# A change to a kernel

A Trainium2 kernel in Tile for eight cores. Each change is traced through the code before it is run; then its result is given, and at the end why.

## The inputs

From the reference program:

~~~python
kernel_name = 'mk_conv_seq_d2_conv_nchw64_1021e3'
~~~

The reference program's inputs, by name, type and shape, before any split over the cores:

~~~text
x: bfloat16 [16, 64, 64, 64]
L0_conv_conv_w1: bfloat16 [64, 64, 3, 3]
L0_conv_conv_b1: bfloat16 [64]
L0_conv_conv_w2: bfloat16 [64, 64, 3, 3]
L0_conv_conv_b2: bfloat16 [64]
L0_conv_in_proj_w: bfloat16 [64, 256]
L0_conv_conv1d_w: bfloat16 [128, 1, 4]
L0_conv_conv1d_b: bfloat16 [128]
L0_conv_x_proj_w: bfloat16 [128, 36]
L0_conv_dt_proj_w: bfloat16 [4, 128]
L0_conv_dt_proj_b: bfloat16 [128]
L0_conv_A_log: bfloat16 [128, 16]
L0_conv_D: bfloat16 [128]
L0_conv_out_proj_w: bfloat16 [128, 64]
L1_conv_w_cam: bfloat16 [64, 64]
L1_conv_w_q: bfloat16 [32, 64]
L1_conv_w_k: bfloat16 [32, 64]
L1_conv_w_v: bfloat16 [64, 64]
L1_conv_w_bn: bfloat16 [64, 128]
~~~

## The kernel

This version passes the check below.

~~~python
import concourse.bass as bass
import concourse.tile as tile
from concourse import mybir
from concourse.masks import make_identity
F32 = mybir.dt.float32
I32 = mybir.dt.int32
BF = mybir.dt.bfloat16
AF = mybir.ActivationFunctionType
ALU = mybir.AluOpType
AX = mybir.AxisListType
T = 1024
CHUNKS = (((0, 1024), (1024, 1024), (2048, 1024), (3072, 1024)),
          ((0, 1024), (1024, 1024), (2048, 1024), (3072, 512), (3584, 512)))
NS = 16
PIECES = ((0, 4), (4, 7), (7, 8))
def input_shard_spec():
    return {"x": (("core_a", "core_b", "hbm"), None, None, None)}
def kernel(tc, ins, outs):
    nc = tc.nc
    out = outs[0]
    with tc.sbuf_pool(name="sb", bufs=1) as sb, tc.psum_pool(name="ps", bufs=1) as ps:
        K(tc, nc, ins, out, sb, ps).run()
class Im:
    pass
class InOrder:
    def __init__(self, tc, eng):
        self.tc, self.eng = tc, eng
    def __getattr__(self, name):
        f = getattr(self.eng, name)
        def g(*a, **k):
            return self.tc.keep_in_program_order(f(*a, **k))
        return g
class Engines:
    def __init__(self, tc, nc):
        self.dram_tensor = nc.dram_tensor
        for e in ("tensor", "vector", "scalar", "gpsimd", "sync"):
            setattr(self, e, InOrder(tc, getattr(nc, e)))
class K:
    def __init__(self, tc, nc, ins, out, sb, ps):
        self.tc, self.nc, self.ins, self.out, self.sb, self.ps = tc, Engines(tc, nc), ins, out, sb, ps
        self.raw = nc
        self.pw = {k[8:]: v for k, v in ins.items() if k.startswith("L0_conv_")}
        self.aw = {k[8:]: v for k, v in ins.items() if k.startswith("L1_conv_")}
        self.n = 0
    def t(self, shape, dt, tag, bufs=1):
        self.n += 1
        return (self.scan if tag in ("da", "dl", "db", "h", "br", "cr") else self.sb).tile(shape, dt, name=f"{tag}_{self.n}", tag=tag, bufs=bufs)
    def big(self):
        self.n += 1
        return self.ps.tile([128, 1024], F32, name=f"big_{self.n}", tag="big", bufs=2)
    def yb(self):
        self.n += 1
        return self.ps.tile([128, 1024], F32, name=f"y_{self.n}", tag="y", bufs=1)
    def mm(self, shape=(128, 512), dt=F32):
        self.n += 1
        tag = "av" if self.swap else "m"
        return self.ps.tile(list(shape), dt, name=f"m_{self.n}", tag=tag, bufs=1)
    def av(self):
        self.n += 1
        if self.late and self.mp is not None:
            self.job_evac()
        self.swap = self.late and not self.swap
        for f in self.pend.pop(self.swap, []):
            f()
        tag = "m" if self.swap else "av"
        return self.ps.tile([128, 512], F32, name=f"av_{self.n}", tag=tag, bufs=1)
    def job(self, pe, evac, eng="v", first=True):
        self.mq[0 if first else 1].append((pe, evac, eng))
    def job_evac(self, eng="va"):
        if self.mp is not None and self.mp[2] in eng:
            ev, x, _ = self.mp
            self.mp = None
            ev(x)
            return True
        return False
    def job_start(self):
        if self.mp is None:
            for q in self.mq:
                if q:
                    pe, ev, e = q.pop(0)
                    self.mp = (ev, pe(), e)
                    return
    def later(self, d, f):
        assert d > 0
        self.misc.setdefault(self.hs + d, []).append(f)
    def run_misc(self):
        for f in self.misc.pop(self.hs, []):
            f()
        self.job_evac()
    def run(self):
        self.misc, self.hs = {}, 0
        scan_pool = self.tc.sbuf_pool(name="scan", bufs=1)
        self.scan = scan_pool.__enter__()
        self.hold, self.inflight, self.block = False, 0, False
        self.tail, self.sends, self.swap, self.late = False, [], False, False
        self.pend = {}
        self.mq, self.mp = ([], []), None
        self.groups, self.units, self.cur_av, self.acc_ev = [], [], None, None
        self.t_dve = self.t_act = 0.0
        z = self.t([128, 512], BF, "P", 3)
        nc0 = self.nc
        nc0.vector.memset(z[:], 0.0)
        pz = self.yb()
        def warm(n):
            for _ in range(n):
                nc0.tensor.matmul(pz[:, 0:512], z[:, 0:128], z[:], start=True, stop=True)
        warm(7)
        self.weights()
        self.conv_alloc()
        self.conv_weights(1, lambda: warm(2))
        self.conv1(0, 16, True)
        self.conv1(16, 17, True)
        self.conv_weights(2, lambda: None)
        self.scan_weights()
        warm(4)
        self.conv2(0, 16, True)
        warm(5)
        im = self.im = [self.setup_image(0), self.setup_image(1)]
        self.pre([(im[0], 0)], [], True)
        steps = [(i, c, k) for i in range(2) for c in range(len(CHUNKS[i])) for k in range(NS // 2)]
        N = len(steps)
        def at(st, f):
            self.misc.setdefault(2 * st, []).append(f)
        at(-3, lambda: self.conv1(17, 33))
        at(-2, self.attn_weights)
        at(0, lambda: self.conv2(16, 32))
        at(2, lambda: self.pre([(im[0], 1)], [(im[0], 0), (im[0], 1)]))
        at(3, lambda: self.conv1(33, 49))
        at(5, lambda: self.conv2(32, 48))
        at(7, lambda: self.pre([(im[0], 2), (im[1], 2)], [(im[0], 2), (im[1], 2)]))
        at(9, lambda: self.conv1(49, 64))
        at(12, lambda: self.conv2(48, 64))
        at(15, lambda: self.pre([(im[0], 3), (im[1], 3)], [(im[0], 3), (im[1], 3)]))
        at(23, lambda: self.pre([(im[1], 0), (im[1], 1)], [(im[1], 0), (im[1], 1)]))
        self.S = {}
        for s in range(-3, N + 2):
            if s + 3 < N:
                i, c, k = steps[s + 3]
                self.loads(s + 3, im[i], c, k)
            if 0 <= s + 2 < N:
                self.da(s + 2)
            for m in range(2):
                self.hs = 2 * s + m
                if 0 <= s < N:
                    self.scan1(s, m)
                if m == 0:
                    self.dbu_ahead(s, N)
                self.run_misc()
                if 0 <= s < N:
                    f = self.S[s].n / T
                    self.fill((3.0 if s < 46 else 3.8) * f, 1.04 * f)
                self.job_start()
                while self.sends:
                    self.sends.pop(0)()
            if 0 <= s < N:
                self.hc(s)
            if 2 <= s <= N + 1:
                self.sums(s - 2)
                i, c, k = steps[s - 2]
                if k == NS // 2 - 1:
                    self.later(2, lambda i=i, c=c: self.post(im[i], c))
        scan_pool.__exit__(None, None, None)
        recv_pool = self.tc.sbuf_pool(name="recv", bufs=1)
        self.recv = recv_pool.__enter__()
        self.tail, self.late, self.nb = True, True, 0
        while self.misc or self.work() or self.mp or any(self.mq):
            self.hs += 1
            self.run_misc()
            if self.work():
                self.unit()
            self.job_start()
            while self.sends:
                self.sends.pop(0)()
        recv_pool.__exit__(None, None, None)
    def fill(self, dve, act):
        self.t_dve += dve
        self.t_act += act
        while self.work() and not self.block and self.t_act + 0.9 <= self.t_dve:
            self.unit()
            self.t_act += 0.9
            if not self.job_evac("a"):
                self.job_start()
        if not self.work():
            self.t_act = max(self.t_act, self.t_dve)
    def weights(self):
        nc, t, pw, aw = self.nc, self.t, self.pw, self.aw
        self.xin = t([128, 64, 64], BF, "vT", 2)
        xf = self.ins["x"].rearrange("b c h w -> (b c) h w")
        self.wb, self.cw, self.cb, self.cbs = [], [], [], []
        for k in (1, 2):
            wb = t([128, 128, 9], BF, "h", 4)
            nc.vector.memset(wb[0:64, 64:128, :], 0.0)
            nc.vector.memset(wb[64:128, 0:64, :], 0.0)
            b0 = t([128, 1], BF, f"cb{k}b")
            self.wb.append((wb, b0))
        def conv_dma(k):
            wb, b0 = self.wb[k - 1]
            for im in range(2):
                (nc.scalar, nc.sync)[im].dma_start(
                    out=wb[64 * im:64 * im + 64, 64 * im:64 * im + 64, :].rearrange("p a b -> p (a b)"),
                    in_=pw[f"conv_w{k}"].rearrange("o i a b -> o (i a b)"))
            for im in range(2):
                nc.scalar.dma_start(out=b0[64 * im:64 * im + 64, :], in_=pw[f"conv_b{k}"][:].unsqueeze(1))
        conv_dma(1)
        nc.sync.dma_start(out=self.xin[:, 0:18, :], in_=xf[:, 0:18, :])
        conv_dma(2)
        D = self.D = {}
        def load(name, shape):
            if name not in D:
                D[name] = t(shape, BF, *{"c1": ("fw", 2), "wj": ("res", 2)}.get(name, (name,)))
            return nc.sync.dma_start
        for im in range(2):
            load("win", [128, 256])(out=D["win"][64 * im:64 * im + 64, :], in_=pw["in_proj_w"][:, :])
        load("xp", [128, 36])(out=D["xp"][:], in_=pw["x_proj_w"][:, :])
        load("dtw", [4, 128])(out=D["dtw"][:], in_=pw["dt_proj_w"][:, :])
        load("c1", [128, 128, 4])(out=D["c1"][:].rearrange("p d j -> p (d j)"),
             in_=pw["conv1d_w"].rearrange("d a j -> (d a j)").unsqueeze(0).broadcast_to([128, 512]))
        for name in ("conv1d_b", "dt_proj_b", "D"):
            load(name, [128, 1])(out=D[name][:], in_=pw[name][:].unsqueeze(1))
        alv = pw["A_log"].rearrange("(g d) n -> n d g", d=8)
        for n in range(NS):
            load("al", [128, NS])(out=D["al"][8 * n:8 * n + 8, :], in_=alv[n])
        for r0, r1 in ((18, 34), (34, 64)):
            nc.sync.dma_start(out=self.xin[:, r0:r1, :], in_=xf[:, r0:r1, :])
        load("wq", [32, 64])(out=D["wq"][:], in_=aw["w_q"][:, :])
        load("wk", [32, 64])(out=D["wk"][:], in_=aw["w_k"][:, :])
        load("wcam", [64, 64])(out=D["wcam"][:], in_=aw["w_cam"][:, :])
        load("wbn", [64, 128])(out=D["wbn"][:], in_=aw["w_bn"][:, :])
        load("wv", [128, 64])(out=D["wv"][64:128, :], in_=aw["w_v"][:, :])
        for im in range(2):
            load("wo", [128, 2, 64])(out=D["wo"][:, im, :], in_=pw["out_proj_w"][:, :])
        self.wo = D["wo"]
        idf = t([128, 128], F32, "idf")
        make_identity(self.raw, idf[:])
        idb = t([128, 128], BF, "idb")
        nc.vector.tensor_copy(idb[:], idf[:])
        self.idf, self.idb = idf, idb
    def conv_weights(self, k, between):
        nc, t = self.nc, self.t
        wb, b0 = self.wb[k - 1]
        wt = t([128, 9, 128], BF, f"cwt{k}")
        for n0, n1, tag in ((0, 5, "m"), (5, 9, "av")):
            p = self.ps.tile([128, 5, 128], BF, name=f"cwp{k}{n0}", tag=tag, bufs=1)
            for j in range(n0, n1):
                self.nc.tensor.transpose(p[:, j - n0, :], wb[:, :, j], self.idb[:])
            nc.vector.tensor_copy(wt[:, n0:n1, :], p[:, 0:n1 - n0, :])
        self.cw.append(wt)
        between()
        b1 = t([128, 1], F32, f"cb{k}f")
        nc.vector.tensor_copy(b1[:], b0[:])
        b2 = t([128, 1], F32, f"cb{k}s")
        nc.vector.tensor_scalar(b2[:], b1[:], 0.01, None, ALU.mult)
        self.cbs.append(b2)
        self.cb.append(b1)
    def scan_weights(self):
        nc, t, D = self.nc, self.t, self.D
        idf, idb = self.idf, self.idb
        self.win, self.xp = D["win"], D["xp"]
        p = self.mm((4, 128), BF)
        nc.tensor.transpose(p[:], self.xp[:, 0:4], idb[:])
        xpT = t([4, 128], BF, "xpT")
        nc.vector.tensor_copy(xpT[:], p[:])
        p = self.mm((128, 128))
        nc.tensor.matmul(p[:], xpT[:], D["dtw"][:], start=True, stop=True)
        self.wdt = t([128, 128], BF, "wdt")
        nc.vector.tensor_copy(self.wdt[:], p[:])
        wj = t([128, 4, 128], BF, "res", 2)
        for j in range(4):
            nc.vector.tensor_tensor(wj[:, j, :], self.win[:, 0:128], D["c1"][:, :, j], ALU.mult)
        self.wj = wj
        def vec(key):
            b1 = t([128, 1], F32, key + "f")
            nc.vector.tensor_copy(b1[:], D[key][:])
            return b1
        self.c1b = vec("conv1d_b")
        self.dtb = vec("dt_proj_b")
        Dv = vec("D")
        self.diagD = t([128, 128], BF, "diagD")
        nc.vector.tensor_scalar(self.diagD[:], idf[:], Dv[:], None, ALU.mult)
        i8 = t([128, 8], F32, "i8")
        nc.vector.tensor_reduce(i8[:], idf[:].rearrange("p (n d) -> p d n", d=8), axis=AX.X, op=ALU.add)
        self.sel = t([128, 4, 32], BF, "sel")
        nc.vector.memset(self.sel[:], 0.0)
        for r in range(4):
            nc.vector.tensor_copy(self.sel[:, r, 8 * r:8 * r + 8], i8[:])
        alf = t([128, NS], F32, "alf")
        nc.vector.tensor_scalar(alf[:], D["al"][:], 85.0, None, ALU.min)
        ae = t([128, NS], F32, "ae")
        nc.scalar.activation(ae[:], alf[:], AF.Exp)
        self.A = t([128, NS], F32, "A")
        nc.vector.tensor_scalar(self.A[:], ae[:], -1.0, None, ALU.mult)
    def attn_weights(self):
        nc, t, D = self.nc, self.t, self.D
        idf, idb = self.idf, self.idb
        self.gT = t([64, 2, 64], BF, "gT")
        self.gb = t([64, 128], F32, "gb")
        self.wvc = t([64, 128], BF, "wvc")
        self.wbnT = t([128, 64], BF, "wbnT")
        ga = t([64, 64], F32, "gabs")
        g1 = t([64, 1], F32, "g1")
        def mm(shape, dt, f):
            def pe():
                p = self.mm(shape, dt)
                f(p)
                return p
            return pe
        def evac_g(p):
            nc.vector.tensor_copy(self.gT[:, 0, :], p[:])
            nc.vector.tensor_copy(self.gT[:, 1, :], p[:])
            nc.scalar.activation(ga[:], p[:], AF.Abs, accum_out=g1[:])
        def evac_b(p):
            g2 = t([64, 1], F32, "g2")
            nc.vector.tensor_reduce(g2[:], p[:], axis=AX.X, op=ALU.add)
            g3 = t([64, 1], F32, "g3")
            nc.vector.tensor_scalar(g3[:], g1[:], g2[:], 0.5, ALU.add, ALU.mult)
            nc.vector.tensor_copy(self.gb[:], g3[:].to_broadcast([64, 128]))
        self.job(mm((64, 64), F32, lambda p: nc.tensor.matmul(p[:], D["wq"][:], D["wk"][:], start=True, stop=True)), evac_g)
        self.job(mm((64, 64), BF, lambda p: nc.tensor.transpose(p[:], D["wcam"][:], idb[0:64, 0:64])),
                 lambda p: nc.vector.tensor_copy(self.wvc[:, 64:128], p[:]))
        self.job(mm((64, 64), F32, lambda p: nc.tensor.transpose(p[:], ga[:], idf[0:64, 0:64])), evac_b)
        self.job(mm((128, 64), BF, lambda p: nc.tensor.transpose(p[:], D["wbn"][:], idb[0:64, 0:64])),
                 lambda p: nc.vector.tensor_copy(self.wbnT[:], p[:]))
        self.job(mm((64, 64), F32, lambda p: nc.tensor.matmul(p[:], D["wv"][64:128, :], self.wbnT[64:128, :], start=True,
                                                              stop=True)),
                 lambda p: nc.vector.tensor_copy(self.wvc[:, 0:64], p[:]))
    def conv_alloc(self):
        self.y1 = self.t([128, 64, 64], BF, "vT", 2)
        self.y2 = self.t([128, 64, 64], BF, "xk", 2)
    def conv1(self, r0, r1, first=False):
        self.conv(self.xin, self.y1, 0, r0, r1, first)
    def conv2(self, r0, r1, first=False):
        self.conv(self.y1, self.y2, 1, r0, r1, first)
    def conv(self, src, dst, k, row0, row1, first):
        nc, t = self.nc, self.t
        taps = [(1, 1)] + [(a, b) for a in range(3) for b in range(3) if (a, b) != (1, 1)]
        self.flush()
        self.block = True
        p = self.big()
        for r0 in range(row0, row1, 8):
            r1 = min(r0 + 8, row1)
            off = 64 * (r0 - row0)
            po = p[:, off:off + 64 * (r1 - r0)].rearrange("p (r w) -> p r w", w=64)
            for q, (dy, dx) in enumerate(taps):
                lo = max(r0, 1 - dy)
                hi = min(r1, 65 - dy)
                wl, wh = max(0, 1 - dx), min(64, 65 - dx)
                self.nc.tensor.matmul(
                    po[:, lo - r0:hi - r0, wl:wh], self.cw[k][:, dy * 3 + dx, :],
                    src[:, lo + dy - 1:hi + dy - 1, wl + dx - 1:wh + dx - 1],
                    start=(q == 0), stop=(q == 8))
        if first:
            self.conv_evac(dst, k, row0, row1, p, first)
        else:
            self.later(1, lambda: self.conv_evac(dst, k, row0, row1, p, first))
    def conv_evac(self, dst, k, row0, row1, p, first):
        nc = self.nc
        self.block = False
        x = p[:, 0:64 * (row1 - row0)]
        y = dst[:, row0:row1, :].rearrange("p r w -> p (r w)")
        if first:
            lo = self.t([128, T], F32, "qp", 2)
            n = 64 * (row1 - row0)
            nc.scalar.activation(lo[:, 0:n], x, AF.Identity, bias=self.cbs[k][:], scale=0.01)
            nc.vector.scalar_tensor_tensor(y, x, self.cb[k][:], lo[:, 0:n], ALU.add, ALU.max)
        else:
            nc.scalar.activation(y, x, AF.Identity, bias=self.cb[k][:])
            def leak():
                z = self.t([128, T], BF, "P", 3)[:, 0:64 * (row1 - row0)]
                nc.vector.tensor_scalar(z, y, 0.01, None, ALU.mult)
                nc.vector.tensor_tensor(y, y, z, ALU.max)
            self.later(2, leak)
            self.t_act += 1.0
    def setup_image(self, i):
        t = self.t
        im = Im()
        im.i = i
        im.u, im.zs, im.dr, im.acc = {}, {}, {}, {}
        im.xk = None
        im.carry = t([128, NS], BF, "carry", 2)
        im.xm = im.res = im.mc = None
        im.done, im.stored, im.piece = [], [], {}
        im.mine = self.nc.dram_tensor(f"mine_{i}", [64, 4096], BF)
        return im
    def pre(self, us_of, zs_of, first=False):
        nc, t = self.nc, self.t
        H = (slice(0, 512), slice(512, 1024))
        us = {}
        self.flush()
        def store(im, name, c, src, rows, eng=nc.scalar):
            d = nc.dram_tensor(f"{name}_{im.i}_{c}", [rows, T], BF)
            im.dr.setdefault(c, {})[name] = d
            if first:
                eng.dma_start(out=d[:, :], in_=src)
            else:
                self.later(2, lambda: nc.sync.dma_start(out=d[:, :], in_=src))
        def project(group, w, taps):
            ps = [self.big() for _ in group]
            for q in range(2):
                for n, j in enumerate(taps):
                    for (im, c), p in zip(group, ps):
                        pt = slice(64 * im.i, 64 * im.i + 64)
                        y = self.y2[pt].rearrange("p r w -> p (r w)")
                        s0 = c * T + 512 * q
                        sh = 3 - j
                        lo = max(s0, sh)
                        nc.tensor.matmul(p[:, 512 * q + lo - s0:512 * q + 512], w(pt, j), y[:, lo - sh:s0 + 512 - sh],
                                         start=(n == 0), stop=(n == len(taps) - 1))
            return ps
        pu = project(us_of, lambda pt, j: self.wj[pt, j, :], (3, 2, 1, 0))
        def rest():
            for (im, c), p in zip(us_of, pu):
                us[im.i, c] = t([128, T], BF, "u", 2)
                nc.scalar.activation(us[im.i, c][:], p[:], AF.Silu, bias=self.c1b[:])
            for (im, c), p in zip(zs_of, project(zs_of, lambda pt, j: self.win[pt, 128:256], (3,))):
                z = t([128, T], BF, "zs", 2)
                nc.scalar.activation(z[:], p[:], AF.Silu)
                store(im, "zs", c, z[:], 128)
            for im, c in us_of:
                u = us[im.i, c]
                de = t([128, T], BF, "de", 2)
                p = self.big()
                for q in range(2):
                    nc.tensor.matmul(p[:, H[q]], self.wdt[:], u[:, H[q]], start=True, stop=True)
                nc.scalar.activation(de[:], p[:], AF.Softplus, bias=self.dtb[:])
                store(im, "de", c, de[:], 128)
                du = t([128, T], BF, "du", 2)
                eng = nc.vector if first else nc.gpsimd
                eng.tensor_tensor(du[:], de[:], u[:], ALU.mult)
                store(im, "du", c, du[:], 128, nc.sync)
            bcs = t([64, T], BF, "bcs", 2)
            p = self.big()
            for q in range(2):
                for n, (im, c) in enumerate(us_of):
                    nc.tensor.matmul(p[32 * n:32 * n + 32, H[q]], self.xp[:, 4:36], us[im.i, c][:, H[q]], start=True,
                                     stop=True, tile_position=(0, 32 * n))
            m = 32 * len(us_of)
            nc.scalar.activation(bcs[0:m, :], p[0:m, :], AF.Copy)
            for n, (im, c) in enumerate(us_of):
                store(im, "bc", c, bcs[32 * n:32 * n + 32, :], 32)
                store(im, "u", c, us[im.i, c][:], 128)
            self.t_act += 2 * len(us_of) + len(zs_of) + 0.9 + 3.9
            self.block = False
        if first:
            rest()
        else:
            self.block = True
            self.later(1, rest)
    def loads(self, s, im, c, k):
        nc, t = self.nc, self.t
        o = Im()
        self.S[s] = o
        t0, n = CHUNKS[im.i][c]
        o.im, o.c, o.k, o.n = im, c, k, n
        dr = im.dr[t0 // T]
        ts = slice(t0 % T, t0 % T + n)
        de, du, bc = dr["de"], dr["du"], dr["bc"]
        if k == 2:
            im.u[c] = t([128, T], BF, "ul", 2)
            nc.sync.dma_start(out=im.u[c][:, 0:n], in_=dr["u"][:, ts])
        if k == 7:
            im.zs[c] = t([128, T], BF, "zl", 2)
            nc.sync.dma_start(out=im.zs[c][:, 0:n], in_=dr["zs"][:, ts])
        dev = de[:, ts].rearrange("(j r d) t -> r d j t", r=4, d=8)
        duv = du[:, ts].rearrange("(j r d) t -> r d j t", r=4, d=8)
        r, jj = k // 2, k % 2
        o.dl = t([128, 2, T], BF, "dl", 3)
        o.db = t([128, 2, T], BF, "db", 4)
        for tile_, view in ((o.dl, dev), (o.db, duv)):
            for m in range(2):
                nc.sync.dma_start(out=tile_[:, m, 0:n],
                                  in_=view[r][:, 2 * jj + m, :].unsqueeze(0).broadcast_to([16, 8, n]))
            if k == 0 and tile_ is o.dl:
                im.br = t([128, T], BF, "br", 2)
                nc.sync.dma_start(out=im.br[:, 0:n], in_=bc[0:16, ts].unsqueeze(1).broadcast_to([16, 8, n]))
        if k == 0:
            im.cr = t([128, T], BF, "cr", 2)
            nc.sync.dma_start(out=im.cr[:, 0:n], in_=bc[16:32, ts].unsqueeze(1).broadcast_to([16, 8, n]))
        o.br, o.cr = im.br, im.cr
    def dbu_ahead(self, s, N):
        for d in (1, 2):
            if 0 <= s + d < N and (d == 2) == ((s + d) % 4 == 3):
                self.dbu(s + d)
    def dbu(self, s):
        o = self.S[s]
        n = o.n
        eng = self.nc.gpsimd if s % 4 == 3 else self.nc.vector
        eng.tensor_tensor(o.db[:, :, 0:n], o.db[:, :, 0:n], o.br[:, 0:n].unsqueeze(1).to_broadcast([128, 2, n]),
                          ALU.mult)
    def da(self, s):
        o = self.S[s]
        o.da = []
        for m in range(2):
            g = 4 * (2 * (o.k % 2) + m) + o.k // 2
            d = self.t([128, T], F32, "da", 6)
            self.nc.scalar.activation(d[:, 0:o.n], o.dl[:, m, 0:o.n], AF.Exp, scale=self.A[:, g:g + 1])
            o.da.append(d)
    def scan1(self, s, m):
        nc = self.nc
        o = self.S[s]
        if m == 0:
            o.h = self.t([128, 2, T], BF, "h", 4)
        g = 2 * o.k + m
        init = 0.0 if o.c == 0 else o.im.carry[:, g:g + 1]
        nc.vector.tensor_tensor_scan(o.h[:, m, 0:o.n], o.da[m][:, 0:o.n], o.db[:, m, 0:o.n], init, ALU.mult, ALU.add)
    def hc(self, s):
        nc = self.nc
        o = self.S[s]
        n = o.n
        if o.c < len(CHUNKS[o.im.i]) - 1:
            nc.gpsimd.tensor_copy(o.im.carry[:, 2 * o.k:2 * o.k + 2].unsqueeze(2), o.h[:, :, n - 1:n])
        nc.gpsimd.tensor_tensor(o.h[:, :, 0:n], o.h[:, :, 0:n], o.cr[:, 0:n].unsqueeze(1).to_broadcast([128, 2, n]),
                                ALU.mult)
    def sums(self, s):
        nc = self.nc
        o = self.S.pop(s)
        im, c = o.im, o.c
        r, jj = o.k // 2, o.k % 2
        if o.k == 0:
            im.py = self.yb()
            for q in range(o.n // 512):
                nc.tensor.matmul(im.py[:, 512 * q:512 * q + 512], self.diagD[:], im.u[c][:, 512 * q:512 * q + 512],
                                 start=True, stop=False)
        for q in range(o.n // 512):
            for m in range(2):
                j = 2 * jj + m
                nc.tensor.matmul(im.py[32 * j:32 * j + 32, 512 * q:512 * q + 512], self.sel[:, r, :],
                                 o.h[:, m, 512 * q:512 * q + 512], start=False, stop=(r == 3),
                                 tile_position=(0, 32 * j))
    def post(self, im, c):
        nc, t = self.nc, self.t
        t0, n = CHUNKS[im.i][c]
        nq = n // 512
        sl = slice(t0, t0 + n)
        H = (slice(0, 512), slice(512, 1024))
        eng = "a" if im.i == 0 else "v"
        yg = t([128, T], BF, "yg", 1)
        nc.vector.tensor_tensor(yg[:, 0:n], im.py[:, 0:n], im.zs[c][:, 0:n], ALU.mult)
        x1 = t([128, T], BF, "x1", 1)
        if im.xk is None:
            im.xk = t([128, 4096], BF, "xk", 2)
            im.qp = t([128, 4096], BF, "qp", 2)
            im.vT = t([128, 32, 192], BF, "vT", 2)
            nc.gpsimd.memset(im.vT[:, :, 64:128], 1.0)
        def out_proj(q):
            def pe():
                p = self.mm()
                self.nc.tensor.matmul(p[:], self.wo[:].rearrange("p a b -> p (a b)"), yg[:, H[q]], start=True, stop=True)
                return p
            def evac(p):
                self.evac(im, x1[:, H[q]], p[:])
                if q == nq - 1:
                    self.later(2 if im.i == 0 else 1, bound)
            self.job(pe, evac, eng)
        def bound():
            xm = t([64, 1], F32, "xm", 4)
            nc.vector.tensor_reduce(xm[:], x1[0:64, 0:n], axis=AX.X, op=ALU.max, apply_absolute_value=True)
            if im.xm is not None:
                xn = t([64, 1], F32, "xm", 4)
                nc.vector.tensor_tensor(xn[:], xm[:], im.xm[:], ALU.max)
                xm = xn
            im.xm = xm
            if c == 0:
                im.x1d = nc.dram_tensor(f"x1_{im.i}", [64, 4096], BF)
            nc.sync.dma_start(out=im.x1d[:, sl], in_=x1[0:64, 0:n])
            x2 = t([64, 1], F32, "x2", 2)
            nc.vector.tensor_tensor(x2[:], xm[:], xm[:], ALU.mult)
            def pe():
                p = self.mm((128, 1))
                self.nc.tensor.matmul(p[:], self.gb[:], x2[:], start=True, stop=True)
                return p
            def evac(p):
                s = t([128, 1], F32, "s", 2)
                nc.vector.tensor_scalar(s[:], p[:], 30.0, None, ALU.is_le)
                im.s = s
                nc.vector.tensor_scalar(im.xk[:, sl], x1[:, 0:n], s[:], None, ALU.mult)
                for q in range(nq):
                    qproj(q)
                for h in range(nq):
                    values(h)
                if t0 + n == 4096:
                    self.fallback(im)
            self.later(1, lambda: self.job(pe, evac))
        def qproj(q):
            def pe():
                p = self.mm()
                self.nc.tensor.matmul(p[:], self.gT[:].rearrange("p a b -> p (a b)"), x1[0:64, H[q]], start=True, stop=True)
                return p
            def evac(p):
                dst = im.qp[:, t0 + 512 * q:t0 + 512 * q + 512]
                if im.i == 0:
                    self.nc.scalar.activation(dst, p[:], AF.Copy, scale=im.s[:])
                    self.t_act += 0.5
                else:
                    nc.vector.tensor_scalar(dst, p[:], im.s[:], None, ALU.mult)
            self.job(pe, evac, eng)
        def values(h):
            m0 = t0 // 128 + 4 * h
            def pe():
                p = self.mm()
                for q in range(4):
                    m = m0 + q
                    self.nc.tensor.matmul(p[:, 128 * q:128 * q + 128], im.xk[0:64, 128 * m:128 * m + 128], self.wvc[:],
                             start=True, stop=True)
                return p
            def evac(p):
                dst = im.vT[:, m0:m0 + 4, :].rearrange("p a (b e) -> p a b e", b=3)[:, :, 0:3:2, :]
                self.evac(im, dst, p[:].rearrange("p (a b e) -> p a b e", a=4, b=2))
                if h == nq - 1:
                    self.extend(im, c)
            self.job(pe, evac, eng)
        for q in range(nq):
            out_proj(q)
    def evac(self, im, dst, src):
        if im.i == 0:
            self.nc.scalar.activation(dst, src, AF.Copy)
            self.t_act += 0.5
        else:
            self.nc.vector.tensor_copy(dst, src)
    def extend(self, im, c):
        t0, n = CHUNKS[im.i][c]
        k1 = (t0 + n) // 128
        pending = {g[1]: g for g in self.groups if g[0] is im}
        for qb in range(k1 // 4):
            if qb in pending:
                pending[qb][3] = k1
            else:
                self.groups.append([im, qb, 0 if qb >= t0 // 512 else t0 // 128, k1])
        if k1 == 32:
            self.groups.sort(key=lambda g: (g[0].i, g[1]) if g[0] is im else (g[0].i, 0))
    def work(self):
        return self.units or self.groups
    def peek(self, j):
        while len(self.units) <= j and self.groups:
            im, qb, m0, m1 = self.groups.pop(0)
            self.units += [[im, qb, m, m == m0, m == m1 - 2, None, (m - m0) // 2] for m in range(m0, m1, 2)]
        return self.units[j] if j < len(self.units) else None
    def energy(self, u):
        if u is None or u[5] is not None:
            return
        im, qb, m = u[0:3]
        if self.tail:
            self.nb += 1
        u[5] = p = self.yb() if self.tail and self.nb % 3 == 0 else self.big()
        self.inflight += 1
        for g in range(2):
            self.nc.tensor.matmul(p[:, 512 * g:512 * g + 512],
                                  im.xk[64 * g:64 * g + 64, 128 * (m + g):128 * (m + g) + 128],
                                  im.qp[64 * g:64 * g + 64, 512 * qb:512 * qb + 512], start=True, stop=True)
    def unit(self):
        nc, t = self.nc, self.t
        u = self.peek(0)
        im, qb, m, first, end, _, _ = u
        self.energy(u)
        if not self.hold:
            self.energy(self.peek(1))
        pt = t([128, 1024], BF, "P", 3)
        nc.scalar.activation(pt[:], u[5][:], AF.Exp)
        self.inflight -= 1
        if not self.hold:
            if not self.tail:
                if not end:
                    self.energy(self.peek(2))
            elif u[6] % 2 == 0:
                self.energy(self.peek(2))
                self.energy(self.peek(3))
        if self.acc_ev is not None:
            self.acc_ev()
            self.acc_ev = None
        if first:
            self.cur_av = self.av()
        po = self.cur_av
        for g in range(2):
            nc.tensor.matmul(po[:], im.vT[:, m + g, 0:128], pt[:, 512 * g:512 * g + 512],
                             start=(first and g == 0), stop=(end and g == 1))
        if end and not self.hold and not self.tail:
            self.energy(self.peek(2))
        self.units.pop(0)
        if end:
            def ev():
                a = t([128, 512], F32, "acc", 9)
                old = im.acc.get(qb)
                r = a[:].bitcast(BF)[:, 0:512] if m == 30 else a[:]
                def close():
                    im.acc[qb] = a
                    if m == 30:
                        im.done.append(qb)
                        if im.mc is not None:
                            self.finals(im)
                if late:
                    if old is None:
                        nc.vector.tensor_copy(r, po[:])
                    else:
                        nc.vector.tensor_tensor(r, po[:], old[:], ALU.add)
                    close()
                else:
                    nc.scalar.activation(r if old is None else a[:], po[:], AF.Copy)
                    self.t_act += 0.48
                    def add():
                        if old is not None:
                            nc.gpsimd.tensor_tensor(r, a[:], old[:], ALU.add)
                        close()
                    self.later(1, add)
            late = self.late
            if self.tail or not self.work():
                ev()
            elif late:
                pend = self.pend.setdefault(self.swap, [])
                pend.append(ev)
                def run():
                    while pend:
                        pend.pop()()
                self.later(1, run)
            else:
                self.acc_ev = ev
    def channel(self, im):
        nc, t = self.nc, self.t
        e0 = t([64, 64], F32, "ce0", 2)
        e = t([64, 64], F32, "ce", 2)
        sm = t([64, 1], F32, "csm", 2)
        nm = t([64, 1], F32, "cnm", 2)
        def energy():
            p = self.mm((64, 64))
            for m in range(32):
                self.nc.tensor.matmul(p[:], im.vT[:, m, 128:192], im.vT[:, m, 128:192], start=(m == 0), stop=(m == 31))
            return p
        def rowmax(p):
            mx = t([64, 1], F32, "cmx", 2)
            nc.vector.tensor_copy(e0[:], p[:])
            nc.vector.tensor_reduce(mx[:], e0[:], axis=AX.X, op=ALU.max)
            nc.vector.tensor_scalar(nm[:], mx[:], -1.0, None, ALU.mult)
            self.later(2, lambda: self.nc.scalar.activation(e[:], e0[:], AF.Exp, bias=nm[:], accum_out=sm[:]))
            self.later(3, normalise)
        def normalise():
            r = t([64, 1], F32, "crc", 2)
            nc.vector.reciprocal(r[:], sm[:])
            at = t([64, 64], BF, "cat", 2)
            nc.vector.tensor_scalar(at[:], e[:], r[:], None, ALU.mult)
            def pe():
                p = self.mm((64, 64))
                self.nc.tensor.matmul(p[:], at[:], self.wbnT[0:64, :], start=True, stop=True)
                return p
            def evac(p):
                im.mc = t([64, 64], BF, "mc", 2)
                nc.vector.tensor_copy(im.mc[:], p[:])
                self.finals(im)
            self.later(1, lambda: self.job(pe, evac))
        self.job(energy, rowmax)
    def finals(self, im):
        done, im.done = im.done, []
        for n, qb in enumerate(done):
            self.later(n + 1, lambda qb=qb: self.final(im, qb))
    def final(self, im, qb):
        nc, t = self.nc, self.t
        a = im.acc[qb][:].bitcast(BF)
        w = [None]
        def pe0():
            p = self.mm((128, 4, 128), BF)
            for j in range(4):
                nc.tensor.transpose(p[:, j, :], a[:, 128 * j:128 * j + 128], self.idb[:])
            return p
        def evac0(p):
            r = t([128, 4], F32, "fr", 2)
            nc.vector.reciprocal(r[:], p[:, :, 64])
            w[0] = t([128, 4, 64], BF, "fw", 2)
            nc.vector.tensor_tensor(w[0][:], p[:, :, 0:64], r[:].unsqueeze(2).to_broadcast([128, 4, 64]), ALU.mult)
            self.later(1, lambda: self.job(pe1, evac1))
        def pe1():
            pf = self.mm((64, 512))
            qs = slice(512 * qb, 512 * qb + 512)
            nc.tensor.matmul(pf[:], im.mc[:], im.xk[0:64, qs], start=True, stop=False)
            for j in range(4):
                nc.tensor.matmul(pf[:, 128 * j:128 * j + 128], w[0][:, j, :], self.idb[:], start=False, stop=(j == 3))
            return pf
        def evac1(pf):
            qs = slice(512 * qb, 512 * qb + 512)
            if im.i == 0:
                res = t([64, 512], BF, "res", 2)[:]
                nc.vector.scalar_tensor_tensor(res, pf[:], im.s[0:64, :], im.xk[0:64, qs], ALU.mult, ALU.add)
                nc.sync.dma_start(out=im.mine[:, qs], in_=res)
                return
            b0, b1 = [p for p in PIECES if p[0] <= qb < p[1]][0]
            h = 256 * (b1 - b0)
            mine = im.piece.setdefault(b0, self.recv_tile([128, h], f"mine_{b0}") if b0 not in im.piece else None)
            lo = 512 * (qb - b0)
            hi = lo + 512
            for half in range(2):
                x0, x1 = max(lo, h * half), min(hi, h * half + h)
                if x0 < x1:
                    nc.vector.scalar_tensor_tensor(
                        mine[64 * half:64 * half + 64, x0 - h * half:x1 - h * half], pf[:, x0 - lo:x1 - lo], im.s[0:64, :],
                        im.xk[0:64, 512 * b0 + x0:512 * b0 + x1], ALU.mult, ALU.add)
            im.stored.append(qb)
            if all(q in im.stored for q in range(b0, b1)):
                self.sends.append(lambda: self.send(im, b0, b1, mine))
        self.job(pe0, evac0, first=False)
    def recv_tile(self, shape, name):
        return self.recv.tile(shape, BF, name=name, tag=name, bufs=1)
    def send(self, im, b0, b1, mine):
        nc = self.raw
        from concourse.kernels.custom_comms.mesh import tile_mesh_allgather_device
        o = self.out.rearrange("(r i) c h w -> r i c (h w)", i=2)[:, im.i, :, 512 * b0:512 * b1]
        h = 256 * (b1 - b0)
        ev = self.recv_tile([128, 8, h], f"every_{im.i}_{b0}")
        tile_mesh_allgather_device(self.tc, ev[:], mine[:], "R p f -> S p R f", replica_groups=[list(range(8))])
        for n in range(2):
            (nc.sync, nc.gpsimd)[n].dma_start(out=o[:, :, h * n:h * n + h].rearrange("r c f -> c r f"),
                                              in_=ev[64 * n:64 * n + 64, :, :])
    def send_first(self):
        im = self.im[0]
        mine = self.recv_tile([128, 2048], "mine_first")
        for n in range(2):
            self.raw.sync.dma_start(out=mine[64 * n:64 * n + 64, :], in_=im.mine[:, 2048 * n:2048 * n + 2048])
        self.send(im, 0, 8, mine)
    def flush(self):
        self.hold = True
        while self.inflight:
            self.unit()
            self.t_act += 0.9
        self.hold = False
    def fallback(self, im):
        tc, nc, t = self.tc, self.raw, self.t
        if im.i == 0:
            self.later(1, lambda: self.channel(im))
            return
        s = t([1, 3], F32, "sall")
        si = t([1, 3], I32, "si")
        for i in range(2):
            self.nc.vector.tensor_copy(s[:, i:i + 1], self.im[i].s[0:1, :])
        self.nc.vector.tensor_tensor(s[:, 2:3], s[:, 0:1], s[:, 1:2], ALU.mult)
        self.nc.vector.tensor_copy(si[:], s[:])
        v = []
        def load():
            v.extend(nc.values_load(si[:, i:i + 1], min_val=0, max_val=1) for i in (2, 0, 1))
        def branch():
            if self.mp is not None:
                self.job_evac()
            if self.tail:
                for j in range(3):
                    self.energy(self.peek(j))
            with tc.If(v[0] < 1):
                for i in range(2):
                    with tc.If(v[1 + i] < 1):
                        self.true_max(self.im[i])
                        if i == 0:
                            nc.sync.dma_start(out=self.im[0].mine[:, :], in_=self.im[0].xk[0:64, :])
            self.sends.append(self.send_first)
            self.later(1, lambda: self.channel(im))
        self.later(2, load)
        self.later(4, branch)
    def true_max(self, im):
        tc, nc, t = self.tc, self.raw, self.t
        X = im.xk[0:64, :]
        nc.sync.dma_start(out=X, in_=im.x1d[:, :])
        vS = [t([128, 16, 64], BF, "de", 2) for _ in range(2)]
        cS = [t([128, 16, 64], BF, "bcs", 2) for _ in range(2)]
        for m in range(32):
            if m % 4 == 0:
                p = self.mm()
            nc.tensor.matmul(p[:, 128 * (m % 4):128 * (m % 4) + 128], X[:, 128 * m:128 * m + 128],
                             self.wvc[:], start=True, stop=True)
            if m % 4 == 3:
                pv = p[:].rearrange("p (a e) -> p a e", a=4)
                ms = slice(m % 16 - 3, m % 16 + 1)
                nc.vector.tensor_copy(vS[m // 16][:, ms, :], pv[:, :, 0:64])
                nc.vector.tensor_copy(cS[m // 16][:, ms, :], pv[:, :, 64:128])
        p = self.mm((64, 64))
        for m in range(32):
            nc.tensor.matmul(p[:], cS[m // 16][:, m % 16, :], cS[m // 16][:, m % 16, :], start=(m == 0), stop=(m == 31))
        mx = t([64, 1], F32, "cmx", 2)
        nc.vector.tensor_reduce(mx[:], p[:], axis=AX.X, op=ALU.max)
        nm = t([64, 1], F32, "cnm", 2)
        nc.vector.tensor_scalar(nm[:], mx[:], -1.0, None, ALU.mult)
        e = t([64, 64], F32, "ce", 2)
        sm = t([64, 1], F32, "csm", 2)
        nc.scalar.activation(e[:], p[:], AF.Exp, bias=nm[:], accum_out=sm[:])
        r = t([64, 1], F32, "crc", 2)
        nc.vector.reciprocal(r[:], sm[:])
        at = t([64, 64], BF, "cat", 2)
        nc.vector.tensor_scalar(at[:], e[:], r[:], None, ALU.mult)
        p = self.mm((64, 64))
        nc.tensor.matmul(p[:], at[:], self.wbnT[0:64, :], start=True, stop=True)
        mc = t([64, 64], BF, "smc")
        nc.vector.tensor_copy(mc[:], p[:])
        qs = t([64, 128], BF, "sq")
        mx8 = t([128, 8], F32, "smx")
        nmx = t([128, 1], F32, "snm")
        sums = t([128, 8], F32, "ssum")
        rs = t([128, 1], F32, "srs")
        acc = t([128, 64], F32, "sacc")
        w = t([128, 64], BF, "sw")
        P = t([128, 512], BF, "P", 3)
        PT = t([128, 4, 128], BF, "P", 3)
        with tc.For_i(0, 4096, 128) as i:
            xq = im.xk[0:64, bass.ds(i, 128)]
            p = self.mm((64, 128))
            nc.tensor.matmul(p[:], self.gT[:, 0, :], xq, start=True, stop=True)
            nc.vector.tensor_copy(qs[:], p[:])
            def energy(b):
                p = self.mm()
                nc.tensor.matmul(p[:], qs[:], X[:, 512 * b:512 * b + 512], start=True, stop=True)
                return p
            for b in range(8):
                p = energy(b)
                nc.vector.tensor_reduce(mx8[:, b:b + 1], p[:], axis=AX.X, op=ALU.max)
            nc.vector.tensor_reduce(nmx[:], mx8[:], axis=AX.X, op=ALU.max)
            nc.vector.tensor_scalar(nmx[:], nmx[:], -1.0, None, ALU.mult)
            for b in range(8):
                p = energy(b)
                nc.scalar.activation(P[:], p[:], AF.Exp, bias=nmx[:], accum_out=sums[:, b:b + 1])
                p = self.mm((128, 4, 128), BF)
                for j in range(4):
                    nc.tensor.transpose(p[:, j, :], P[:, 128 * j:128 * j + 128], self.idb[:])
                nc.vector.tensor_copy(PT[:], p[:])
                p = self.mm((128, 64))
                for j in range(4):
                    nc.tensor.matmul(p[:], PT[:, j, :], vS[b // 4][:, 4 * (b % 4) + j, :], start=(j == 0), stop=(j == 3))
                if b == 0:
                    nc.vector.tensor_copy(acc[:], p[:])
                else:
                    nc.vector.tensor_tensor(acc[:], p[:], acc[:], ALU.add)
            nc.vector.tensor_reduce(rs[:], sums[:], axis=AX.X, op=ALU.add)
            nc.vector.reciprocal(rs[:], rs[:])
            nc.vector.tensor_scalar(w[:], acc[:], rs[:], None, ALU.mult)
            p = self.mm((64, 128))
            nc.tensor.matmul(p[:], w[:], self.idb[:], start=True, stop=False)
            nc.tensor.matmul(p[:], mc[:], xq, start=False, stop=False)
            nc.tensor.matmul(p[:], self.idb[0:64, 0:64], xq, start=False, stop=True)
            nc.vector.tensor_copy(im.xk[64:128, bass.ds(i, 128)], p[:])
        nc.sync.dma_start(out=X, in_=im.xk[64:128, :])
~~~

## The check

Each version is built for the chip and then run in the instruction-level simulator with its race detector on. The run must end, and the outputs must be finite and agree with the reference within bounds. A version can fail by a data race, a semaphore race, a deadlock, NaN or inf, wrong values, a read of memory that it has not written, or a refusal by the build. The simulator fills memory that was never written with NaN and refuses most reads of bytes that still belong to an earlier tile. Tile gives a tile its slot at its first write; tiles of one tag take their slots in the order in which the code first writes them, while other ready work may be reordered; a deadlock over slots is found when the kernel is built.

## Change 1, to the kernel above

~~~diff
--- before.py
+++ after.py
@@ -379,6 +379,7 @@
         im.carry = t([128, NS], BF, "carry", 2)
         im.xm = im.res = im.mc = None
         im.done, im.stored, im.piece = [], [], {}
+        im.final = i == 0
         im.mine = self.nc.dram_tensor(f"mine_{i}", [64, 4096], BF)
         return im
     def pre(self, us_of, zs_of, first=False):
@@ -746,6 +747,8 @@
             self.later(1, lambda: self.job(pe, evac))
         self.job(energy, rowmax)
     def finals(self, im):
+        if not im.final:
+            return
         done, im.done = im.done, []
         for n, qb in enumerate(done):
             self.later(n + 1, lambda qb=qb: self.final(im, qb))
@@ -819,8 +822,8 @@
         self.hold = False
     def fallback(self, im):
         tc, nc, t = self.tc, self.raw, self.t
+        self.later(1, lambda: self.channel(im))
         if im.i == 0:
-            self.later(1, lambda: self.channel(im))
             return
         s = t([1, 3], F32, "sall")
         si = t([1, 3], I32, "si")
@@ -844,7 +847,9 @@
                         if i == 0:
                             nc.sync.dma_start(out=self.im[0].mine[:, :], in_=self.im[0].xk[0:64, :])
             self.sends.append(self.send_first)
-            self.later(1, lambda: self.channel(im))
+            im.final = True
+            if im.mc is not None:
+                self.finals(im)
         self.later(2, load)
         self.later(4, branch)
     def true_max(self, im):
@@ -866,16 +871,16 @@
         p = self.mm((64, 64))
         for m in range(32):
             nc.tensor.matmul(p[:], cS[m // 16][:, m % 16, :], cS[m // 16][:, m % 16, :], start=(m == 0), stop=(m == 31))
-        mx = t([64, 1], F32, "cmx", 2)
+        mx = t([64, 1], F32, "tcmx", 2)
         nc.vector.tensor_reduce(mx[:], p[:], axis=AX.X, op=ALU.max)
-        nm = t([64, 1], F32, "cnm", 2)
+        nm = t([64, 1], F32, "tcnm", 2)
         nc.vector.tensor_scalar(nm[:], mx[:], -1.0, None, ALU.mult)
-        e = t([64, 64], F32, "ce", 2)
-        sm = t([64, 1], F32, "csm", 2)
+        e = t([64, 64], F32, "tce", 2)
+        sm = t([64, 1], F32, "tcsm", 2)
         nc.scalar.activation(e[:], p[:], AF.Exp, bias=nm[:], accum_out=sm[:])
-        r = t([64, 1], F32, "crc", 2)
+        r = t([64, 1], F32, "tcrc", 2)
         nc.vector.reciprocal(r[:], sm[:])
-        at = t([64, 64], BF, "cat", 2)
+        at = t([64, 64], BF, "tcat", 2)
         nc.vector.tensor_scalar(at[:], e[:], r[:], None, ALU.mult)
         p = self.mm((64, 64))
         nc.tensor.matmul(p[:], at[:], self.wbnT[0:64, :], start=True, stop=True)
@@ -888,8 +893,8 @@
         rs = t([128, 1], F32, "srs")
         acc = t([128, 64], F32, "sacc")
         w = t([128, 64], BF, "sw")
-        P = t([128, 512], BF, "P", 3)
-        PT = t([128, 4, 128], BF, "P", 3)
+        P = t([128, 512], BF, "u", 2)
+        PT = t([128, 4, 128], BF, "zs", 2)
         with tc.For_i(0, 4096, 128) as i:
             xq = im.xk[0:64, bass.ds(i, 128)]
             p = self.mm((64, 128))
~~~

### Trace

1. The hunks in order.
 - `setup_image`: new attribute `im.final = i == 0`.
 - `finals`: returns early while `im.final` is false.
 - `fallback`: `self.later(1, lambda: self.channel(im))` now runs for both images, so image 1's channel job moves ahead of the `tc.If`. `branch` ends with `im.final = True` and a conditional `finals`.
 - `true_max`: tags cmx, cnm, ce, csm, crc, cat become tcmx, tcnm, tce, tcsm, tcrc, tcat, with two buffers each.
 - `true_max`: `P` moves to tag u and `PT` to tag zs.

2. Name check. `im.final` sits on an `Im` object, while `self.final(im, qb)` is a method of `K`. The two names do not meet. Every `Im` passed to `finals` comes from `setup_image`, which sets the attribute; the `Im` objects made in `loads` never go there.

3. Is image 1's `vT` complete when the early channel energy reads `im.vT[:, m, 128:192]` for m = 0..31? The last `bound` evac queues `qproj(0)` and `values(0)` (nq = 1 for the chunk (3584, 512)) and then calls `fallback`. Let that be h0. Earlier chunks' jobs left the FIFO `mq[0]` before that. At h0 `job_start` takes `qproj`. At h0+1 `channel` appends its energy job behind `values`; `qproj` is evacuated and `values` starts. At h0+2 `values` is evacuated, writing blocks 28..31 through the `0:3:2` slice, and the energy job starts. `job_start` only runs a job when `self.mp is None`, so the energy matmuls are traced after that evacuation. The `Engines` wrapper keeps program order and Tile draws the RAW edge on `vT`.

4. What crosses the `tc.If`? At h0+3 `rowmax` normally runs. It writes `e0`, `mx` and `nm`, and registers the Exp for h0+5 and `normalise` for h0+6. `branch` is at h0+4. If the energy tile were still pending, `if self.mp is not None: self.job_evac()` drains it, since the default `eng="va"` accepts "v". So no tile of `self.mm` is live when `true_max` takes the m or av tag. `cur_av` uses the other tag, and in the tail `ev()` runs at once. The PSUM banks stay 2×2 for big, 2 for y, 1 for m and 1 for av, which is eight.

5. Slots across the branch. `e` and `sm` are named in `channel` but first written at h0+5, after the block; `e0` and `nm` live through it. With the old tags `true_max` would have drawn from cnm while `nm` of image 1 was held. The t-prefixed tags have two buffers for two `true_max` calls, and nothing else uses them. ce0, ce, csm, cnm, cmx, crc and cat are now used once per image with two buffers. No slot cycle appears.

6. Tags u and zs. `P` is [128,512] bf16, 1024 bytes, and `PT` is [128,4,128] bf16, 1024 bytes; the slots are 2048. Earlier u tiles are read last by the store in `store`, two half-steps after `rest`, and zs tiles likewise. The last `pre` is at step 23, long before the tail, and `im.u` holds ul tiles rather than u tiles. Both are written in `true_max` before they are read: the Exp writes all of `P`, and `tensor_copy(PT[:], p[:])` writes all of `PT`. Nothing takes u or zs afterwards, so no later tile waits on a release inside the block.

7. Space, in bytes per partition, rounded to 32.
 - P 6144, vT 24576, xk 16384, qp 16384: 63488.
 - Weights and constants through `g3` and carry: 14592, giving 78080.
 - u, zs, de, du, bcs, ul, zl: 28672, giving 106752. yg and x1: 4096, giving 110848. xm, x2, s: 256, giving 111104.
 - acc 9×2048 = 18432, giving 129536. Channel tags and mc: 1792. fr, sall, si: 128. `true_max` private tags: 896. That gives 132352.
 - scan: da 24576, dl 12288, db 16384, h 16384, br and cr 8192 = 77824. Old total 210176.
 The new tags add 4×64 + 512 + 256 = 1024, giving 211200. The Trainium skill puts the usable size at about 208 KiB, so about 1,600 bytes remain. In the tail recv needs 73728 where scan had 77824, so that phase is looser; any private space of the gather is not printed.

8. Do the finals of image 1 still wait for the branch? `final` reads `im.xk` in `pe1` and `evac1`, and `true_max` rewrites `im.xk`. A final traced before the `If` would use the old `xk`. Three callers reach `finals`: `close`, the channel evac, and `branch`. The first two hit `if not im.final: return` until `branch` sets the flag after the `If`. The early return comes before `done, im.done = im.done, []`, so the list is kept. After the branch, either `mc` exists and `finals` runs there, or the channel evac calls it. By step 4's timing `mc` arrives near h0+8, so the evac calls it. Each qb is taken once.

9. Does the moved channel see different data? It reads `vT`, `wvc`-derived values and `wbnT`, and `true_max` writes none of these; it writes `xk` and its own scratch, and `branch` writes DRAM `mine`. If the fallback is taken for image 1, `im.s` is 0 and `final` gives `pf * 0 + xk`. `pf` stays finite, because the zero rows give `e` = 1 and `sm` = 64. The result is unchanged.

10. Could the early channel job starve image 0's finals in `mq[1]`, so that `send_first` reads `mine` before it is written? The energy job takes one slot at h0+2. Image 0's `post` for chunk 3 comes near hs 68, and the sort in `extend` puts its groups first. Its 16 final jobs share slots with roughly seven image-1 jobs per 16 half-steps. The tail begins at hs 148 (N = 72), so image 0's finals have drained well before h0.

11. The acc ring. Image 1 has at most eight accumulators plus one being replaced, with nine buffers. The finals that free them waited for the branch before the change too, and `branch` is still at h0+4, so no further tile is held.

12. Accumulation. The energy group puts 32 matmuls in one own bank, `start` at m = 0 and `stop` at 31. The `av` and energy-unit groups sit in other banks, so their `first_mm` clears cannot reach its bits; the Trainium skill confines a clear to one 2 KiB bank and the written quadrants.

13. Weighing. No fault was met. The tightest figure is the about 1,600 bytes of step 7. The riskiest access is the early read of image 1's `vT`, closed by the FIFO `mq[0]` and `if self.mp is None`; the early `mc` is kept from `xk` by `if not im.final`. The forecast is a pass.

Verdict before the run: it passes the check (chance of passing: 85 in 100).

### Result

The version passed the check.

## Why change 1 passed

A near version deadlocked:

~~~text
concourse.bass_interp.DeadlockException: Deadlock detected!
Tile cnm_1185_4414 (needed by I-4316, BassTileConditionalBlock from kernel.py::843) is waiting for a slot of tag 'cnm' of pool 'sb' (bufs=2); only 1 of that tag's slots is held (by cnm_1161_4208), but this control-flow block can't start until as many are free as its body uses.
If the tiles on a line above must be live at the same time, raise bufs= for their tag or give some of them another tag.
Core 0, ins I-4899, InstMatmult from kernel.py::31 deadlocked waiting for instruction I-4895, InstDMACopy from kernel.py::934 to complete in instruction I-4899
[cut]
~~~

From that version to this one:

~~~diff
--- before.py
+++ after.py
@@ -872,14 +872,14 @@
         for m in range(32):
             nc.tensor.matmul(p[:], cS[m // 16][:, m % 16, :], cS[m // 16][:, m % 16, :], start=(m == 0), stop=(m == 31))
-        mx = t([64, 1], F32, "cmx", 2)
+        mx = t([64, 1], F32, "tcmx", 2)
         nc.vector.tensor_reduce(mx[:], p[:], axis=AX.X, op=ALU.max)
-        nm = t([64, 1], F32, "cnm", 2)
+        nm = t([64, 1], F32, "tcnm", 2)
         nc.vector.tensor_scalar(nm[:], mx[:], -1.0, None, ALU.mult)
-        e = t([64, 64], F32, "ce", 2)
-        sm = t([64, 1], F32, "csm", 2)
+        e = t([64, 64], F32, "tce", 2)
+        sm = t([64, 1], F32, "tcsm", 2)
         nc.scalar.activation(e[:], p[:], AF.Exp, bias=nm[:], accum_out=sm[:])
-        r = t([64, 1], F32, "crc", 2)
+        r = t([64, 1], F32, "tcrc", 2)
         nc.vector.reciprocal(r[:], sm[:])
-        at = t([64, 64], BF, "cat", 2)
+        at = t([64, 64], BF, "tcat", 2)
         nc.vector.tensor_scalar(at[:], e[:], r[:], None, ALU.mult)
         p = self.mm((64, 64))
~~~

The version holds at the moved channel job, which now straddles the `tc.If`. `rowmax` writes `nm` and defers its reader with `self.later(2, ...)`. Traced from h0, the half-step that calls `fallback`, the write is at h0+3, `branch` at h0+4 and the Exp at h0+5. So image 1's `nm` is live while the conditional block waits to start.

The block's body holds two `true_max` calls, each taking one `nm`. In the near version both came from tag `cnm` with two buffers.

The deciding rule comes from the message: "this control-flow block can't start until as many are free as its body uses". The body needs two, and one is held by `cnm_1161_4208`, image 1's channel `nm`, named only 24 tiles before the body's `cnm_1185_4414`. Its reader stands behind the block in the code and first writes `e` of tag `ce`, which in the near version the body writes earlier, so it cannot go ahead of the block. The lead message line names the slot and the block that waits for it; the listed Matmult and DMA are likely followers of the stall.

`nm = t([64, 1], F32, "tcnm", 2)` gives the body two slots that nothing outside uses. `e0` also lives across the block, but the body never takes `ce0`; `e` and `sm` are first written after it.

The original kernel was protected by calling `channel` for image 1 only after the block.

On a chip. No chip run of this version is shown, and a pass in the simulator leaves that open.

The trace in hindsight. The forecast was right. Step 5 decided it: it saw that the old tags would draw from `cnm` while `nm` is held, and that the new ones are private. It did not state the whole-block admission rule, which the message supplies. One reason in step 9 is too narrow: `im.s` comes from a running maximum, so chunks before the one that fails the bound keep a nonzero `xk`, and `e` = 1 with `sm` = 64 holds only if the first chunk already fails. The channel part of `pf` is finite all the same, because the row maximum is subtracted before the Exp, which keeps `sm` between 1 and 64. The space sum of step 7 recounts to 211200, with about 1,600 bytes under about 212,800; the pass settles the gather's unprinted private space as far as the build goes. Step 10 rested on an estimate of when image 0's finals drain; the pass shows no fault there under the simulator only. Whether the `tc.If` arm itself was executed is not shown by the result, so step 9's fallback values are not run.

To carry over. When work is moved so that a tile is written before a Tile conditional block and read after it, count for each tag the slots the block's body uses, over all its calls, plus those held across it. The body can use one slot per tile it takes, up to all of the tag's slots; here four `vS` tiles pass on the two slots of `de`. Where the tile held across is not one the body uses and its reader cannot go ahead of the block, a tag shared with the body needs that many buffers, or the body or the held tile needs its own tag.
